# A change to a kernel

A Trainium2 kernel in raw Bass. Each change is traced through the code before it is run; then its result is given, and at the end why.

## The inputs

From the reference program:

~~~python
kernel_name = 'mk_macaron_d1_jaxref_r4_1f1334'
~~~

The reference program's inputs, by name, type and shape:

~~~text
L0_attn_x: float32 [8, 1024, 256]
L0_attn_Wa: float32 [256, 64]
L0_attn_ba: float32 [64]
L0_attn_Wb: float32 [256, 64]
L0_attn_bb: float32 [64]
L0_attn_Wc: float32 [256, 64]
L0_attn_bc: float32 [64]
L0_attn_Wd: float32 [256, 256]
L0_attn_bd: float32 [256]
L0_attn_Wy: float32 [64, 256]
L0_attn_by: float32 [256]
L0_ffn_ln_gamma: float32 [256]
L0_ffn_ln_beta: float32 [256]
L0_ffn_fc1_q: int32 [256, 1024]
L0_ffn_fc1_scales: float32 [2, 1024]
L0_ffn_fc1_bias: float32 [1024]
L0_ffn_fc2_q: int32 [1024, 256]
L0_ffn_fc2_scales: float32 [8, 256]
L0_ffn_fc2_bias: float32 [256]
~~~

## The kernel

This version passes the check below. Parts that the changes do not touch are left out, as marked.

~~~python
from contextlib import ExitStack
import concourse.bass as bass
from concourse import mybir
ALU = mybir.AluOpType
ACT = mybir.ActivationFunctionType
AX = mybir.AxisListType
F32 = mybir.dt.float32
F32R = mybir.dt.float32r
I32 = mybir.dt.int32
P = 128
TILE = 512
SUB = TILE // P
LAG = 4
WIDE = 4096.0
EPS = 1e-5
ZERO_POINT = 128.0
def macaron_kernel(nc, x, wa, ba, wb, bb, wc, bc, wd, bd, wy, by, gamma, beta,
                   q1, s1, b1, q2, s2, b2, out):
    B, S, D = x.shape
    N = wa.shape[1]
    F = q1.shape[1]
    NT = B * S // TILE
# ... lines 23 to 43 stand in the diff
    assert s1.shape[0] == KC and s2.shape[0] == FC
    x_view = x.rearrange("b s d -> (b s) d").rearrange("(t a p) d -> p t a d", p=P, a=SUB)
    out_view = out.rearrange("b s d -> (b s) d").rearrange("(t a p) d -> p t a d", p=P, a=SUB)
    R_S1, R_B1 = 0, KC * FC
    R_S2 = R_B1 + FC
    R_B2 = R_S2 + FC * KC
    R_GAMMA = R_B2 + KC
    R_BETA = R_GAMMA + KC
    R_AB = R_BETA + KC
    R_C = R_AB + 1
    ROWS = R_C + 1
    with ExitStack() as ctx:
        def sb(name, shape, dt=F32):
            return ctx.enter_context(nc.sbuf_tensor(name, shape, dt))
        def sem(name):
            return ctx.enter_context(nc.semaphore(name))
        resid = sb("resid", [P, NT, SUB, D])
        q1_int = sb("q1_int", [P, KC, F], I32)
# ... lines 62 to 73 stand in the diff
        wd_sb = sb("wd_sb", [P, KC, D])
        wc_parts = sb("wc_parts", [P, KC, 2, N], F32R)
        wy_hi = sb("wy_hi", [P, D], F32R)
        wy_lo = sb("wy_lo", [P, D], F32R)
        bias_parts = sb("bias_parts", [N, 2, D], F32R)
# ... lines 79 to 82 left out
        minus_half = sb("minus_half", [P, 2 * SUB])
        stats = sb("stats", [P, SUB, 6])
        mean_var = sb("mean_var", [P, SUB, 2])
        neg_mean = sb("neg_mean", [P, SUB])
        var_terms = sb("var_terms", [P, 2 * SUB])
        rstd = sb("rstd", [P, 2 * SUB])
        res_scale = sb("res_scale", [P, SUB])
        res_shift = sb("res_shift", [P, SUB])
        wait_holder = sb("wait_holder", [P, 1])
        silu_table = sb("silu_table", [P, 1])
        xhat = sb("xhat", [P, SUB, D])
        h_full = sb("h_full", [P, KC, TILE])
        h_hi = sb("h_hi", [P, 2, KC, TILE], F32R)
        h_lo = sb("h_lo", [P, 2, KC, TILE], F32R)
# ... lines 97 to 108 stand in the diff
        xn_hi, xn_lo = h_hi, h_lo
        a_sb, b_sb, c_sb = u_sb[0:N, :, :], y_sb[0:N, 0:2, :], g_full[0:N, :, :]
        drive, state = y_sb[0:N, 2:4, :], z_acc[0:N, 0, :, :]
        scratch = q1_int[:, :, :].bitcast(F32).rearrange("p k f -> p (k f)").rearrange("p (b n) -> p b n", n=TILE)
        c_part, c_sum, cs_full = (scratch[0:N, i, :] for i in range(3))
        cs_parts = sb("cs_parts", [P, 2, TILE], F32R)
        raw = resid[:, NT - 1, :, :].rearrange("p a d -> p (a d)")
        bias_raw = raw[0:N, 0:2 * D].rearrange("p (b d) -> p b d", b=2)
        wy_raw = raw[:, 2 * D:3 * D]
        wc_raw = raw[:, 3 * D:3 * D + KC * N].rearrange("p (k n) -> p k n", k=KC)
        ps_fc1 = ctx.enter_context(nc.psum_tensor("ps_fc1", [P, 2, KC, TILE], F32))
        ps_z = ctx.enter_context(nc.psum_tensor("ps_z", [P, 3, TILE], F32))
        ps_tr = ctx.enter_context(nc.psum_tensor("ps_tr", [P, TILE], F32))
# ... lines 122 to 135 left out
        rows_turned = sem("rows_turned")
        cols_ready = sem("cols_ready")
        q1_ready = sem("q1_ready")
# ... lines 139 to 146 stand in the diff
        flag_ready = sem("flag_ready")
        wide_full = sem("wide_full")
        wide_ready = sem("wide_ready")
# ... lines 150 to 155 left out
        terms_ready = sem("terms_ready")
        rstd_ready = sem("rstd_ready")
        res_terms = sem("res_terms")
        xhat_ready = sem("xhat_ready")
        resid_scaled = sem("resid_scaled")
        turned = sem("turned")
# ... lines 162 to 167 left out
        g_hi_ready = sem("g_hi_ready")
        g_ready = sem("g_ready")
        fc2_done = sem("fc2_done")
        z_added = [sem(f"z{n}_added") for n in range(KC)]
        back_done = sem("back_done")
# ... lines 173 to 187 left out
        mix_added = sem("mix_added")
        def col(r):
            return cols[:, r:r + 1]
# ... lines 191 to 213 stand in the diff
            tile(1, 1, 1, 2)
            with eng.Fori(0, PAIRS) as i:
                tile(2 * i + 2, 0, 2, 2)
# ... lines 217 to 224 left out
        def _(sp):
            sp.dma_start(resid[:, 0, :, :], x_view[:, 0, :, :]).then_inc(x_loaded[0], 16)
            sp.wait_ge(rows_zero, 1)
            small = [(s1.rearrange("k (c p) -> (k c) p", p=P), R_S1, KC * FC),
                     (b1.rearrange("(c p) -> c p", p=P), R_B1, FC),
                     (s2.rearrange("g (n p) -> (g n) p", p=P), R_S2, FC * KC),
                     (b2.rearrange("(n p) -> n p", p=P), R_B2, KC),
                     (gamma.rearrange("(k p) -> k p", p=P), R_GAMMA, KC),
# ... lines 233 to 242 stand in the diff
                sp.dma_start(dst, src.rearrange("(k p) n -> p k n", p=P)).then_inc(mixer_loaded, 16)
            sp.wait_ge(raw_zero, 1)
            for at in (0, N):
                sp.dma_start(wy_raw[at:at + N, :], wy).then_inc(mixer_loaded, 16)
            for at in (0, 32):
                for i, v in enumerate((by, bd)):
                    bias = v.rearrange("(a b n) -> a b n", a=1, b=1).broadcast_to([1, 2, D])
                    sp.dma_start(bias_raw[at + i:at + i + 1, :, :], bias).then_inc(mixer_loaded, 16)
            with sp.Fori(0, NT // 2 - 2) as i:
                for par in range(2):
                    sp.wait_ge(x_loaded[par], 16 * i + 16)
                    sp.dma_start(resid[:, 2 * i + (2 + par), :, :],
                                 x_view[:, 2 * i + (2 + par), :, :]).then_inc(x_loaded[par], 16)
            sp.wait_ge(mixer_ready, 1)
            for par in range(2):
                sp.wait_ge(x_loaded[par], 8 * NT - 16)
                sp.dma_start(resid[:, NT - 2 + par, :, :],
                             x_view[:, NT - 2 + par, :, :]).then_inc(x_loaded[par], 16)
            with sp.Fori(0, NT) as t:
                sp.wait_ge(ffn_added, 2 * t + (2 * NT + 2))
                sp.dma_start(out_view[:, t, :, :], resid[:, t, :, :]).then_inc(stored, 16)
            sp.wait_ge(stored, 16 * NT)
        @block.gpsimd
        def _(pool):
# ... lines 267 to 274 left out
            nc.gpsimd.memset(bias_raw, 0.0).then_inc(raw_zero, 1)
            for v, r, at in ((ba, R_AB, 0), (bb, R_AB, N), (bc, R_C, N)):
                pool.dma_start(rows[r:r + 1, at:at + N],
# ... lines 278 to 283 stand in the diff
                                            EPS * EPS, ALU.mult, ALU.add)
                nc.gpsimd.tensor_scalar(neg_mean[:, :], mean_var[:, :, 0], -1.0, 0.0, ALU.mult,
                                        ALU.add).then_inc(terms_ready, 1)
                pool.wait_ge(terms_ready, ln + 1)
                n = 2 * SUB if twice else SUB
                nc.gpsimd.tensor_tensor(rstd[:, 0:n], var_terms[:, 0:n], minus_half[:, 0:n],
                                        ALU.pow).then_inc(rstd_ready, 1)
            def normalise(ln, t, twice, blocks=range(SUB)):
                if blocks[0] == 0:
                    pool.wait_ge(rstd_ready, ln + 1)
                    wait(pool, turned, 2 * ln)
                at = SUB if twice else 0
                for a in blocks:
                    last = nc.gpsimd.tensor_scalar(xhat[:, a, :], resid[:, t, a, :], neg_mean[:, a:a + 1],
                                                   rstd[:, at + a:at + a + 1], ALU.add, ALU.mult)
                if blocks[-1] == SUB - 1:
                    last.then_inc(xhat_ready, 1)
            def h_low(ln, ff, par, c):
                pool.wait_ge(h_hi_ready, 2 * ff + (c + 1))
# ... lines 303 to 313 stand in the diff
                                        ALU.subtract).then_inc(xn_ready, 1)
            def cs_low(t, par):
                pool.wait_ge(cs_hi_ready, t + 1)
                pool.wait_ge(xhat_ready, t + (NT + 3))
                nc.gpsimd.tensor_tensor(cs_parts[N:2 * N, par, :], cs_full, cs_parts[0:N, par, :].bitcast(F32),
                                        ALU.subtract).then_inc(cs_lo_ready, 1)
                pool.wait_ge(cs_lo_ready, t + 1)
            def feed_forward(ff0, ln0):
# ... lines 322 to 354 stand in the diff
                    cs_low(t - 1, 1 - par)
                twice = behind < 2
                rsqrt(t + (NT + 2), twice)
                for c in range(KC):
                    if behind:
                        xn_low(t + 1, 1 - par, c)
                    else:
                        h_low(2 * NT, NT, 0, c)
                normalise(t + (NT + 2), 1 - behind if twice else t + 2, twice)
# ... lines 364 to 367 left out
        def _(act):
            act.dma_start(q1_int[:, :, :], q1.rearrange("(k p) f -> p k f", p=P)).then_inc(q1_loaded, 16)
            act.dma_start(q2_int[:, :, :], q2.rearrange("(g p) d -> p g d", p=P)).then_inc(q2_loaded, 16)
            act.wait_ge(consts_ready, 2)
            nc.scalar.activation(silu_table[:, :], minus_half[:, 0:1], ACT.Silu)
            act.wait_ge(q1_loaded, 16)
            nc.scalar.activation(q1_sb[:, :, :], q1_int[:, :, :], ACT.Copy, bias=-ZERO_POINT).then_inc(q1_ready, 1)
# ... lines 375 to 383 stand in the diff
                    act.wait_ge(turned, 2 * ln + (c + 1))
                    wait(act, h_ready, 2 * ff + (c - 1))
                    nc.scalar.activation(h_full[:, c, :], bank[:, :], ACT.Identity, bias=col(R_BETA + c),
                                         scale=col(R_GAMMA + c)).then_inc(turned_out, 1)
                if 1 in outs:
                    act.wait_ge(turned_out, 2 * ln + (c + 1))
                    wait(act, fc1_done, FC * ff - FC)
                    nc.scalar.activation(h_hi[:, par, c, :], h_full[:, c, :], ACT.Copy).then_inc(h_hi_ready, 1)
            def first_group(step, f):
                act.wait_ge(fc1_done, step + 1)
# ... lines 394 to 410 stand in the diff
                    act.wait_ge(turned, 2 * t + (2 * NT + c + 1))
                    nc.scalar.activation(xn[:, par, c, :], bank[:, :], ACT.Copy)
                if 1 in outs:
                    if type(t) is int and t < 2:
                        act.wait_ge(fc1_done, FC * (NT - 1 + t))
                    nc.scalar.activation(xn_hi[:, par, c, :], bank[:, :], ACT.Copy).then_inc(turned_out, 1)
            def feed_forward(ff0, ln0):
                def tile(t, par, before, behind):
# ... lines 419 to 443 stand in the diff
                nc.scalar.activation(a_sb[:, par, :], ps_ab[0:N, :], ACT.Sigmoid,
                                     bias=cols[0:N, R_AB:R_AB + 1]).then_inc(a_ready, 1)
                nc.scalar.activation(b_sb[:, par, :], ps_ab[N:2 * N, :], ACT.Identity,
                                     bias=cols[N:2 * N, R_AB:R_AB + 1]).then_inc(b_ready, 1)
                act.wait_ge(c_done, t + 1)
                nc.scalar.activation(c_part, ps_c[N:2 * N, :], ACT.Identity,
                                     bias=cols[N:2 * N, R_C:R_C + 1]).then_inc(c_part_ready, 1)
                for c in range(KC) if before else ():
                    if behind:
# ... lines 453 to 460 left out
                wait(act, mix_done, 2 * t - 2)
                nc.scalar.activation(cs_parts[0:N, par, :], cs_full, ACT.Copy).then_inc(cs_hi_ready, 1)
# ... lines 463 to 467 left out
        def _(dve):
            def statistics(t, blocks=range(SUB)):
                for a in blocks:
                    last = nc.vector.bn_stats(stats[:, a, :], resid[:, t, a, :])
                if blocks[-1] == SUB - 1:
                    last.then_inc(stats_done, 1)
            def variance(ln):
                dve.wait_ge(stats_done, ln + 1)
                wait(dve, terms_ready, ln)
                nc.vector.memset(wait_holder[:, :], 0.0)
                for a in range(SUB):
                    last = nc.vector.bn_aggr(mean_var[:, a, :], stats[:, a, :])
                last.then_inc(aggr_done, 1)
            def residual(ln, ff, t, blocks=range(SUB)):
                if blocks[0] == 0:
                    dve.wait_ge(xhat_ready, ln + 1)
                    nc.vector.tensor_scalar(res_scale[:, :], rstd[:, 0:SUB], 0.5, 1.0, ALU.mult, ALU.add)
                    nc.vector.scalar_tensor_tensor(out=res_shift[:, :], in0=mean_var[:, :, 0], scalar=-0.5,
                                                   in1=rstd[:, 0:SUB], op0=ALU.mult,
                                                   op1=ALU.mult).then_inc(res_terms, 1)
                    dve.wait_ge(res_terms, ff + 1)
                for a in blocks:
                    last = nc.vector.tensor_scalar(resid[:, t, a, :], resid[:, t, a, :], res_scale[:, a:a + 1],
                                                   res_shift[:, a:a + 1], ALU.mult, ALU.add)
                if blocks[-1] == SUB - 1:
                    last.then_inc(resid_scaled, 1)
            def second_group(step, f):
                dve.wait_ge(u_ready, step + 1)
                wait(dve, g_hi_ready, step - 3)
# ... lines 497 to 521 stand in the diff
                part = resid[:, t, 2 * half:2 * half + 2, :]
                nc.vector.scalar_tensor_tensor(out=part, in0=bank.rearrange("p (a d) -> p a d", a=2),
                                               scalar=0.25, in1=part, op0=ALU.mult,
                                               op1=ALU.add).then_inc(ffn_added, 1)
            def feed_forward(ff0, ln0):
                def tile(t, par, before, behind):
# ... lines 528 to 535 stand in the diff
                        if before or here:
                            add_group(*group, range(1, KC))
# ... lines 538 to 545 stand in the diff
                            t2, twice = (t + 2, True) if behind >= 2 else (1 - behind, False)
                            if f == STATISTICS_AT[0] and twice and ff0 == 0:
                                dve.wait_ge(x_loaded[par], 8 * t + (32 if par == 0 else 24))
                            if f in STATISTICS_AT:
# ... lines 550 to 557 stand in the diff
                    dve.wait_ge(x_loaded[0], 16)
# ... lines 559 to 580 stand in the diff
                nc.vector.tensor_scalar(ones[:, :], ident[0:N, :], 0.0, 1.0, ALU.mult, ALU.add)
                dve.wait_ge(mixer_loaded, 16 * 10)
# ... lines 583 to 586 left out
                nc.vector.tensor_tensor(wc_parts[:, :, 1, :], wc_raw, wc_parts[:, :, 0, :].bitcast(F32),
                                        ALU.subtract)
                nc.vector.tensor_tensor(wy_lo[:, :], wy_raw, wy_hi[:, :].bitcast(F32), ALU.subtract)
                nc.vector.tensor_tensor(bias_parts[32:34, :, :], bias_raw[32:34, :, :],
                                        bias_parts[32:34, :, :].bitcast(F32),
                                        ALU.subtract).then_inc(mixer_ready, 1)
            def add_mixer(t, par, half):
                dve.wait_ge(mix_done, 2 * t + (half + 1))
                part = resid[:, t, 2 * half:2 * half + 2, :]
                nc.vector.tensor_tensor(part, ps_mix[:, par, half, :].rearrange("p (a d) -> p a d", a=2), part,
                                        ALU.add).then_inc(mix_added, 1)
            def largest_of(i, q, ready, count):
                dve.wait_ge(ready, count)
                nc.vector.tensor_reduce(out=largest[:, i:i + 1], in_=q[:, :, :].bitcast(F32), axis=AX.XY,
                                        op=ALU.max, apply_absolute_value=True).then_inc(largest_found, 1)
            def find_width():
# ... lines 603 to 610 left out
                                        ALU.is_ge).then_inc(flag_ready, 1)
                dve.wait_ge(flag_ready, 1)
# ... lines 613 to 620 stand in the diff
                        dve.wait_ge(wide_full, i + 1)
                        nc.vector.tensor_tensor(low, whole.bitcast(F32), high.bitcast(F32),
                                                ALU.subtract).then_inc(wide_ready, 1)
            feed_forward(0, 0)
            def scan(t, par):
                dve.wait_ge(b_ready, t + 1)
                nc.vector.scalar_tensor_tensor(out=drive[:, par, :], in0=a_sb[:, par, :], scalar=1.0,
                                               in1=b_sb[:, par, :], op0=ALU.subtract,
                                               op1=ALU.mult).then_inc(drive_ready, 1)
                dve.wait_ge(drive_ready, t + 1)
                nc.vector.tensor_tensor_scan(state[:, par, :], a_sb[:, par, :], drive[:, par, :],
                                             state[:, 0, TILE - 1:TILE] if par else 0.0,
                                             ALU.mult, ALU.subtract).then_inc(state_ready, 1)
            def mixer_tile(t, par, before, behind):
                twice = behind < 2
                t2 = 1 - behind if twice else t + 2
                if before:
                    statistics(t2)
# ... lines 639 to 641 left out
                nc.vector.tensor_tensor(c_sum, ps_c[0:N, :], c_part, ALU.add).then_inc(c_sum_ready, 1)
                if before:
                    for half in range(2):
                        add_mixer(t - 1, 1 - par, half)
                dve.wait_ge(state_ready, t + 1)
# ... lines 647 to 654 stand in the diff
        def _(pe):
            pe.wait_ge(consts_ready, 1)
# ... lines 657 to 659 left out
            def turn(ln, c, bank=ps_tr, banks=1):
                pe.wait_ge(xhat_ready, ln + 1)
                wait(pe, turned_out, 2 * ln + (c - banks + 1))
                for a in range(SUB):
                    last = nc.tensor.transpose(bank[:, a * P:(a + 1) * P], xhat[:, a, c * P:(c + 1) * P],
                                               ident[:, :])
                last.then_inc(turned, 1)
            def products(out, pairs, start=True, stop=True):
                for i, (w, v) in enumerate(pairs):
                    last = nc.tensor.matmul(out, w, v, start=start and i == 0, stop=stop and i == len(pairs) - 1)
                return last
            def fc1(step, ff, f, par):
                if f == 0:
                    pe.wait_ge(h_ready, 2 * ff + 2)
                wait(pe, y_ready, step - 1)
                for k in range(KC):
                    last = products(ps_fc1[:, f % 2, k, :],
# ... lines 677 to 700 stand in the diff
                    at = (2 * half + a) * P
                    for n in range(KC):
                        last = nc.tensor.transpose(bank[:, a * D + n * P:a * D + (n + 1) * P],
                                                   z_acc[:, par, n, at:at + P], ident[:, :])
                last.then_inc(back_done, 1)
            def feed_forward(ff0, ln0):
                def tile(t, par, before, behind):
# ... lines 708 to 720 stand in the diff
                        if before and f in TURN_BACK_AT:
                            turn_back(ff - 1, 1 - par, TURN_BACK_AT.index(f),
                                      2 * ln + (4 if behind or ff0 == 0 else 2))
# ... lines 724 to 730 stand in the diff
                            pe.wait_ge(turned_out, 2 * NT + 2)
                            pe.wait_ge(y_ready, FC * NT - 1)
# ... lines 733 to 735 left out
                        turn(NT + 1, f)
                if ff0:
                    for half in range(2):
                        turn_back(end - 1, 1, half, 6 * NT, back_banks[half])
            def d_products(t, par, half):
# ... lines 741 to 743 left out
                for a in range(2):
                    at = (2 * half + a) * P
# ... lines 746 to 757 left out
            def wait_bank(bank):
                chunk, count = filled_before(bank, FC, 0, NT - 1, 1)
                pe.wait_ge(z_added[chunk], count)
            def mixer_tile(t, par, before, behind):
# ... lines 762 to 766 left out
                products(ps_ab, [(wab_sb[:, k, :], xn[:, par, k, :]) for k in range(KC)]).then_inc(ab_done, 1)
# ... lines 768 to 785 left out
                wait(pe, mix_added, 2 * t - 2)
# ... lines 787 to 796 left out
            for c in range(KC):
                turn(0, c, (ps_tr, ps_tr2)[c], 2)
            pe.wait_ge(largest_found, 3)
            nc.tensor.transpose(ps_z[0:1, 0, 0:P], largest[:, 2:3], ident[:, :]).then_inc(largest_turned, 1)
            pe.wait_ge(cols_ready, 1)
            pe.wait_ge(flag_ready, 1)
# ... lines 803 to 809 stand in the diff
                program()
_INS = ['L0_attn_x', 'L0_attn_Wa', 'L0_attn_ba', 'L0_attn_Wb', 'L0_attn_bb', 'L0_attn_Wc', 'L0_attn_bc',
# ... lines 812 to 830 left out
~~~

## The check

Each version is built for the chip and then run in the instruction-level simulator with its race detector on. The run must end, and the outputs must be finite and agree with the reference within bounds. A version can fail by a data race, a semaphore race, a deadlock, NaN or inf, wrong values, a read of memory that it has not written, or a refusal by the build. The simulator fills memory that was never written with NaN and refuses most reads of bytes that still belong to an earlier tile. The race detector takes semaphore waits and drains, with what follows from them, as order. Queue order serves between TensorE's matmuls and transposes, except in the row-tile case below; on another engine it does not order a compute instruction's write after an earlier compute instruction's read, whatever the distance. It also counts as data races, when nothing orders them, two engines on one PSUM bank and 32-partition quadrant, reads included; two matmuls from different row tiles of one tiling mode into one bank and quadrant; and two Pool instructions in which different Q7 cores both read or both write the same 16 partitions, the cores being counted from each operand's start partition. A wait on an engine's compute instruction covers its earlier compute instructions. Most reads of SBUF or PSUM bytes last written under another tensor's name are refused, padding included.

## Change 1, to the kernel above

~~~diff
--- before.py
+++ after.py
@@ -23,21 +23,19 @@
     KC = D // P
     FC = F // P
     PAIRS = (NT - 4) // 2
-    SCALED = (4, 3)
-    scaled_groups = (range(0, SCALED[0]), range(FC - SCALED[1], FC))
-    whole_groups = (range(SCALED[0], FC), range(0, FC - SCALED[1]))
-    SUMS = tuple(len(whole) + 1 for whole in whole_groups)
-    FIRST = (1, 0, 1, 1, 0, 0, 1, 0)
-    BANKS = (((1, 1, 1, 1, 2, 1, 1, 0), (0, 0, 2, 0, 0, 2, 2, 2)),
-             ((0, 0, 0, 0, 2, 0, 0, 1), (1, 1, 2, 1, 1, 2, 2, 2)))
-    STATISTICS_AT = (1, 2)
-    VARIANCE_AT = 2
-    RSQRT_AT = 3
-    NORMALISE_AT = ((4, 5), (5, 6))
-    RESIDUAL_AT = (7, 7)
-    TURN_AT = ((1, 3), (2, 4))
-    TURN_OUT_AT = ((1, 2, 3, 4), (2, 3, 4, 5))
-    LOWER_PART_AT = ((3, 4), (3, 5))
+    NATIVE = 2
+    SPLIT = FC - NATIVE
+    SUMS = SPLIT + 1
+    BANKS = (((1, 1, 2, 1, 0, 2, 1, 0), (0, 0, 0, 2, 1, 0, 2, 1)),
+             ((2, 2, 1, 2, 0, 1, 2, 0), (0, 0, 0, 1, 2, 0, 1, 2)))
+    RESIDUAL_AT = (4, 5)
+    STATISTICS_AT = (4, 5)
+    VARIANCE_AT = 5
+    RSQRT_AT = 6
+    NORMALISE_AT = (6, 7)
+    TURN_AT = (1, 3)
+    TURN_OUT_AT = (1, 2, 3, 4)
+    LOWER_PART_AT = (3, 5)
     TURN_BACK_AT = (5, 7)
     ADD_AT = (5, 7)
     assert KC == 2 and 2 * N == P and S == 2 * TILE and FC == 8 and NT % 2 == 0
@@ -62,12 +60,9 @@
         q2_int = sb("q2_int", [P, FC, D], I32)
         q1_sb = sb("q1_sb", [P, KC, F], F32R)
         q1_low = sb("q1_low", [P, KC, F], F32R)
-        whole_place = (slice(0, FC - SCALED[0]), slice(FC - SCALED[0], KC * FC - sum(SCALED)))
-        scaled_place = (slice(0, SCALED[0]), slice(SCALED[0], sum(SCALED)))
-        q2_sb = sb("q2_sb", [P, KC * FC - sum(SCALED), P], F32R)
-        q2_low = sb("q2_low", [P, KC * FC - sum(SCALED), P], F32R)
-        w2_hi = sb("w2_hi", [P, sum(SCALED), P], F32R)
-        w2_lo = sb("w2_lo", [P, sum(SCALED), P], F32R)
+        q2_sb = sb("q2_sb", [P, SPLIT, D], F32R)
+        q2_low = sb("q2_low", [P, SPLIT, D], F32R)
+        w2_full = sb("w2_full", [P, NATIVE, D])
         largest = sb("largest", [P, 4])
         wide_flag = sb("wide_flag", [1, 1], I32)
         wab_sb = sb("wab_sb", [P, KC, 2 * N])
@@ -97,12 +92,12 @@
         u_sb = sb("u_sb", [P, 2, TILE])
         y_sb = sb("y_sb", [P, 4, TILE])
         g_full = sb("g_full", [P, 2, TILE])
+        g_native = sb("g_native", [P, NATIVE, TILE])
         g_hi = sb("g_hi", [P, 4, TILE], F32R)
         g_lo = sb("g_lo", [P, 4, TILE], F32R)
         z_acc = sb("z_acc", [P, 2, KC, TILE])
-        s2_wide, w2_full = (z_acc[:, b, :, :].rearrange("p k (j d) -> p (k j) d", d=P)[:, 0:sum(SCALED), :]
-                            for b in range(2))
-        q2_groups = q2_int[:, :, :].rearrange("p g (n d) -> p g n d", n=KC)
+        s2_wide = z_acc[:, 0, :, :].rearrange("p k n -> p (k n)")[:, 0:NATIVE * D].rearrange(
+            "p (g d) -> p g d", g=NATIVE)
         assert FC * D == 2 * KC * TILE
         xn = q2_int[:, :, :].bitcast(F32).rearrange("p g d -> p (g d)")\
             .rearrange("p (b k n) -> p b k n", b=2, k=KC)
@@ -139,8 +134,6 @@
         q2_ready = sem("q2_ready")
         s2_loaded = sem("s2_loaded")
         w2_int_ready = sem("w2_int_ready")
-        w2_full_ready = sem("w2_full_ready")
-        w2_hi_ready = sem("w2_hi_ready")
         w2_ready = sem("w2_ready")
         largest_found = sem("largest_found")
         largest_turned = sem("largest_turned")
@@ -191,23 +184,25 @@
         def wait(eng, signal, count):
             if type(count) is not int or count > 0:
                 eng.wait_ge(signal, count)
-        def in_sum(g, n):
-            return g in scaled_groups[n]
-        def sum_ends(g, n):
-            return g == scaled_groups[n][-1]
-        def added_before(g, n):
-            return max(g - SCALED[0] + 1, 0) if n == 0 else min(g, FC - SCALED[1])
-        def groups_of(x, groups, n):
-            return x[:, groups[n][0]:groups[n][-1] + 1, n, :]
+        def native(g):
+            return g < NATIVE
+        def added_after(g):
+            return max(g - NATIVE + 2, 1)
+        def split_count(ff, g):
+            return SPLIT * ff + (g - NATIVE)
+        def split_slot(g, par):
+            return (g - NATIVE + SPLIT * par) % 4
+        def slot_free(step, g):
+            return 2 * step - (6 if g - 4 >= NATIVE else 2 * (FC - SPLIT) + 6)
         def bank_of(g, n, par):
             return ps_z[:, BANKS[par][n][g], :]
         def filled_before(bank, g, n, ff, par):
-            here = [(j, m) for j in range(FC) for m in (FIRST[j], 1 - FIRST[j])]
+            here = [(j, m) for j in range(FC) for m in range(KC)]
             before = here[:here.index((g, n))] if g < FC else here
             for back, uses, p in ((0, before, par), (1, here, 1 - par)):
                 for j, m in reversed(uses):
                     if BANKS[p][m][j] == bank:
-                        return m, SUMS[m] * (ff - back) + (added_before(j, m) + 1)
+                        return m, SUMS * (ff - back) + added_after(j)
         halves = (range(0, SUB // 2), range(SUB // 2, SUB))
         def over_tiles(eng, tile):
             tile(0, 0, 0, 2)
@@ -233,10 +228,8 @@
                      (beta.rearrange("(k p) -> k p", p=P), R_BETA, KC)]
             for src, r, n in small:
                 sp.dma_start(rows[r:r + n, :], src).then_inc(rows_loaded, 16)
-            for n in range(KC):
-                scales = s2[scaled_groups[n][0]:scaled_groups[n][-1] + 1, n * P:(n + 1) * P]
-                sp.dma_start(s2_wide[:, scaled_place[n], :], scales.rearrange("(o j) d -> o j d", o=1).broadcast_to(
-                    [P, SCALED[n], P])).then_inc(s2_loaded, 16)
+            sp.dma_start(s2_wide, s2[0:NATIVE, :].rearrange("(o g) d -> o g d", o=1).broadcast_to(
+                [P, NATIVE, D])).then_inc(s2_loaded, 16)
             sp.dma_start(resid[:, 1, :, :], x_view[:, 1, :, :]).then_inc(x_loaded[1], 16)
             for dst, src in ((wab_sb[:, :, 0:N], wa), (wab_sb[:, :, N:2 * N], wb), (wc_raw, wc),
                              (wd_sb[:, :, :], wd)):
@@ -278,6 +271,7 @@
                                v.rearrange("(a n) -> a n", a=1)).then_inc(mixer_rows_loaded, 16)
             def rsqrt(ln, twice):
                 pool.wait_ge(aggr_done, ln + 1)
+                wait(pool, xhat_ready, ln)
                 nc.gpsimd.tensor_scalar(var_terms[:, 0:SUB], mean_var[:, :, 1], EPS, 1.0, ALU.add, ALU.mult)
                 if twice:
                     nc.gpsimd.tensor_scalar(var_terms[:, SUB:2 * SUB], mean_var[:, :, 1], 1.0 + EPS,
@@ -303,11 +297,14 @@
                 wait(pool, fc1_done, FC * ff - FC)
                 nc.gpsimd.tensor_tensor(h_lo[:, par, c, :], h_full[:, c, :], h_hi[:, par, c, :].bitcast(F32),
                                         ALU.subtract).then_inc(h_ready, 1)
-            def g_low(step, slot):
+            def g_low(ff, g, par):
+                if native(g):
+                    return
+                step, slot = FC * ff + g, split_slot(g, par)
                 pool.wait_ge(g_hi_ready, step + 1)
-                wait(pool, fc2_done, 2 * step - 6)
-                nc.gpsimd.tensor_tensor(g_lo[:, slot % 4, :], g_full[:, slot % 2, :],
-                                        g_hi[:, slot % 4, :].bitcast(F32), ALU.subtract).then_inc(g_ready, 1)
+                wait(pool, fc2_done, slot_free(step, g))
+                nc.gpsimd.tensor_tensor(g_lo[:, slot, :], g_full[:, g % 2, :], g_hi[:, slot, :].bitcast(F32),
+                                        ALU.subtract).then_inc(g_ready, 1)
             def xn_low(t, par, c):
                 pool.wait_ge(turned_out, 2 * t + (2 * NT + c + 1))
                 nc.gpsimd.tensor_tensor(xn_lo[:, par, c, :], xn[:, par, c, :], xn_hi[:, par, c, :].bitcast(F32),
@@ -322,33 +319,34 @@
                 def tile(t, par, before, behind):
                     ff, ln = t + ff0, t + ln0
                     for f in range(FC):
-                        if before or f >= 1:
-                            g_low(FC * ff + (f - 1), f + 7)
-                        if behind >= 1 and f in LOWER_PART_AT[not before]:
-                            h_low(ln + 1, ff + 1, 1 - par, LOWER_PART_AT[not before].index(f))
-                        elif ff0 == 0 and f in LOWER_PART_AT[not before]:
-                            xn_low(0, 0, LOWER_PART_AT[not before].index(f))
+                        if f >= 1:
+                            g_low(ff, f - 1, par)
+                        elif before:
+                            g_low(ff - 1, FC - 1, 1 - par)
+                        if f in LOWER_PART_AT:
+                            if behind >= 1:
+                                h_low(ln + 1, ff + 1, 1 - par, LOWER_PART_AT.index(f))
+                            elif ff0 == 0:
+                                xn_low(0, 0, LOWER_PART_AT.index(f))
                         if behind >= 2 or ff0 == 0:
                             t2, twice = (t + 2, True) if behind >= 2 else (1 - behind, False)
                             if f == RSQRT_AT:
                                 rsqrt(ln + 2, twice)
-                            if f in NORMALISE_AT[not before]:
-                                normalise(ln + 2, t2, twice, halves[NORMALISE_AT[not before].index(f)])
+                            if f in NORMALISE_AT:
+                                normalise(ln + 2, t2, twice, halves[NORMALISE_AT.index(f)])
                 if ff0 == 0:
                     rsqrt(ln0, True)
                     normalise(ln0, 0, True)
                     for c in range(KC):
                         h_low(ln0, ff0, 0, c)
-                    pool.wait_ge(s2_loaded, 16 * KC)
-                    pool.wait_ge(w2_int_ready, KC)
-                    nc.gpsimd.tensor_tensor(w2_full, w2_full, s2_wide, ALU.mult).then_inc(w2_full_ready, 1)
                     rsqrt(ln0 + 1, True)
                     normalise(ln0 + 1, 1, True)
-                    pool.wait_ge(w2_hi_ready, 1)
-                    nc.gpsimd.tensor_tensor(w2_lo[:, :, :], w2_full, w2_hi[:, :, :].bitcast(F32),
-                                            ALU.subtract).then_inc(w2_ready, 1)
+                    pool.wait_ge(s2_loaded, 16)
+                    pool.wait_ge(w2_int_ready, 1)
+                    nc.gpsimd.tensor_tensor(w2_full[:, :, :], w2_full[:, :, :], s2_wide,
+                                            ALU.mult).then_inc(w2_ready, 1)
                 each_tile(tile)
-                g_low(FC * (ff0 + NT) - 1, 7)
+                g_low(ff0 + NT - 1, FC - 1, 1)
             feed_forward(0, 0)
             def mixer_tile(t, par, before, behind):
                 if before:
@@ -375,9 +373,8 @@
             act.wait_ge(rows_turned, 1)
             nc.scalar.activation(cols[:, :], ps_tr2[:, 0:ROWS], ACT.Copy).then_inc(cols_ready, 1)
             act.wait_ge(q2_loaded, 16)
-            for n in range(KC):
-                nc.scalar.activation(q2_sb[:, whole_place[n], :], groups_of(q2_groups, whole_groups, n),
-                                     ACT.Copy, bias=-ZERO_POINT).then_inc(q2_ready, 1)
+            nc.scalar.activation(q2_sb[:, :, :], q2_int[:, NATIVE:FC, :], ACT.Copy,
+                                 bias=-ZERO_POINT).then_inc(q2_ready, 1)
             act.wait_ge(cols_ready, 1)
             def affine(ln, ff, par, c, outs=(0, 1), bank=ps_tr):
                 if 0 in outs:
@@ -394,17 +391,23 @@
                 wait(act, y_ready, step - 1)
                 nc.scalar.activation(u_sb[:, f % 2, :], ps_fc1[:, f % 2, 0, :], ACT.Identity,
                                      bias=col(R_B1 + f), scale=col(R_S1 + f)).then_inc(u_ready, 1)
-            def first_sum(step, ff, par):
-                act.wait_ge(fc2_done, 2 * step + (1 + FIRST[SCALED[0] - 1]))
-                wait(act, back_done, 2 * ff - 2)
-                nc.scalar.activation(z_acc[:, par, 0, :], bank_of(SCALED[0] - 1, 0, par), ACT.Identity,
-                                     bias=col(R_B2)).then_inc(z_added[0], 1)
-            def silu(step, slot):
+            def first_sum(ff, par):
+                for n in range(KC):
+                    act.wait_ge(fc2_done, 2 * (FC * ff + (NATIVE - 1)) + (n + 1))
+                    wait(act, back_done, 2 * ff - 2)
+                    nc.scalar.activation(z_acc[:, par, n, :], bank_of(NATIVE - 1, n, par), ACT.Identity,
+                                         bias=col(R_B2 + n)).then_inc(z_added[n], 1)
+            def silu(ff, g, par):
+                step = FC * ff + g
                 act.wait_ge(y_ready, step + 1)
-                wait(act, g_ready, step - 1)
-                nc.scalar.activation(g_full[:, slot % 2, :], y_sb[:, slot % 4, :], ACT.Silu)
-                wait(act, fc2_done, 2 * step - 6)
-                nc.scalar.activation(g_hi[:, slot % 4, :], y_sb[:, slot % 4, :],
+                if native(g):
+                    wait(act, fc2_done, 2 * step - 14)
+                    nc.scalar.activation(g_native[:, g, :], y_sb[:, g % 4, :], ACT.Silu).then_inc(g_hi_ready, 1)
+                    return
+                wait(act, g_ready, split_count(ff, g) - 1)
+                nc.scalar.activation(g_full[:, g % 2, :], y_sb[:, g % 4, :], ACT.Silu)
+                wait(act, fc2_done, slot_free(step, g))
+                nc.scalar.activation(g_hi[:, split_slot(g, par), :], y_sb[:, g % 4, :],
                                      ACT.Silu).then_inc(g_hi_ready, 1)
             def turn_out(t, par, c, outs=(0, 1), bank=ps_tr):
                 if 0 in outs:
@@ -419,25 +422,25 @@
                     ff, ln = t + ff0, t + ln0
                     for f in range(FC):
                         first_group(FC * ff + f, f)
-                        if before or f >= 1:
-                            silu(FC * ff + (f - 1), f + 7)
-                        if behind and f in TURN_OUT_AT[not before]:
-                            c, rounded = divmod(TURN_OUT_AT[not before].index(f), 2)
-                            affine(ln + 1, ff + 1, 1 - par, c, (rounded,))
-                        elif ff0 == 0 and f in TURN_OUT_AT[not before]:
-                            c, rounded = divmod(TURN_OUT_AT[not before].index(f), 2)
-                            turn_out(0, 0, c, (rounded,))
-                        if f - LAG == SCALED[0] - 1:
-                            first_sum(FC * ff + (f - LAG), ff, par)
+                        if f >= 1:
+                            silu(ff, f - 1, par)
+                        elif before:
+                            silu(ff - 1, FC - 1, 1 - par)
+                        if f in TURN_OUT_AT:
+                            c, rounded = divmod(TURN_OUT_AT.index(f), 2)
+                            if behind:
+                                affine(ln + 1, ff + 1, 1 - par, c, (rounded,))
+                            elif ff0 == 0:
+                                turn_out(0, 0, c, (rounded,))
+                        if f - LAG == NATIVE - 1:
+                            first_sum(ff, par)
                 if ff0 == 0:
                     for c in range(KC):
                         affine(ln0, ff0, 0, c, bank=(ps_tr, ps_tr2)[c])
-                    for n in range(KC):
-                        nc.scalar.activation(w2_full[:, scaled_place[n], :],
-                                             groups_of(q2_groups, scaled_groups, n), ACT.Copy,
-                                             bias=-ZERO_POINT).then_inc(w2_int_ready, 1)
+                    nc.scalar.activation(w2_full[:, :, :], q2_int[:, 0:NATIVE, :], ACT.Copy,
+                                         bias=-ZERO_POINT).then_inc(w2_int_ready, 1)
                 over_tiles(act, tile)
-                silu(FC * (ff0 + NT) - 1, 7)
+                silu(ff0 + NT - 1, FC - 1, 1)
             feed_forward(0, 0)
             def mixer_tile(t, par, before, behind):
                 act.wait_ge(ab_done, t + 1)
@@ -497,25 +500,13 @@
                 nc.vector.scalar_tensor_tensor(out=y_sb[:, f % 4, :], in0=ps_fc1[:, f % 2, 1, :],
                                                scalar=col(R_S1 + FC + f), in1=u_sb[:, f % 2, :],
                                                op0=ALU.mult, op1=ALU.add).then_inc(y_ready, 1)
-            def add_group(step, ff, g, par, turns=range(KC)):
-                for turn in turns:
-                    n = abs(FIRST[g] - turn)
-                    if in_sum(g, n) and (n == 0 or not sum_ends(g, n)):
-                        continue
-                    dve.wait_ge(fc2_done, 2 * step + (turn + 1))
-                    z, bank, scale = z_acc[:, par, n, :], bank_of(g, n, par), col(R_S2 + KC * g + n)
-                    if added_before(g, n) == 0:
-                        wait(dve, back_done, 2 * ff - 2)
-                    else:
-                        dve.wait_ge(z_added[n], SUMS[n] * ff + added_before(g, n))
-                    if in_sum(g, n):
-                        op = nc.vector.tensor_tensor(z, bank, z, ALU.add)
-                    elif added_before(g, n) == 0:
-                        op = nc.vector.tensor_scalar(z, bank, scale, col(R_B2 + n), ALU.mult, ALU.add)
-                    else:
-                        op = nc.vector.scalar_tensor_tensor(out=z, in0=bank, scalar=scale, in1=z,
-                                                            op0=ALU.mult, op1=ALU.add)
-                    op.then_inc(z_added[n], 1)
+            def add_group(ff, g, par, parts=range(KC)):
+                for n in parts if not native(g) else ():
+                    dve.wait_ge(fc2_done, 2 * (FC * ff + g) + (n + 1))
+                    dve.wait_ge(z_added[n], SUMS * ff + (added_after(g) - 1))
+                    z = z_acc[:, par, n, :]
+                    nc.vector.scalar_tensor_tensor(out=z, in0=bank_of(g, n, par), scalar=col(R_S2 + KC * g + n),
+                                                   in1=z, op0=ALU.mult, op1=ALU.add).then_inc(z_added[n], 1)
             def add_ffn(ff, t, half, bank=back_banks[0]):
                 dve.wait_ge(back_done, 2 * ff + (half + 1))
                 dve.wait_ge(resid_scaled, ff + 1)
@@ -528,8 +519,7 @@
                     ff, ln = t + ff0, t + ln0
                     for f in range(FC):
                         here = f >= LAG
-                        group = (FC * ff + (f - LAG), ff if here else ff - 1, (f - LAG) % FC,
-                                 par if here else 1 - par)
+                        group = (ff if here else ff - 1, (f - LAG) % FC, par if here else 1 - par)
                         if before or here:
                             add_group(*group, range(1))
                         second_group(FC * ff + f, f)
@@ -538,8 +528,8 @@
                         if ff0 and not before and f == 0:
                             for half in range(2):
                                 add_mixer(NT - 1, 1, half)
-                        if behind >= 1 and f == 0:
-                            residual(ln + 1, ff + 1, t + 1, range(2, SUB))
+                        if behind >= 1 and f in RESIDUAL_AT:
+                            residual(ln + 1, ff + 1, t + 1, halves[RESIDUAL_AT.index(f)])
                         if ff0 == 0 and not before and f == 3:
                             prepare_mixer()
                         if behind >= 2 or ff0 == 0:
@@ -550,8 +540,6 @@
                                 statistics(t2, halves[STATISTICS_AT.index(f)])
                             if f == VARIANCE_AT:
                                 variance(ln + 2)
-                            if f == RESIDUAL_AT[not before] and twice:
-                                residual(ln + 2, ff + 2, t + 2, range(2))
                         if before and f in ADD_AT:
                             add_ffn(ff - 1, t - 1, ADD_AT.index(f))
                 if ff0 == 0:
@@ -559,22 +547,19 @@
                     statistics(0)
                     variance(ln0)
                     largest_of(0, q1_sb, q1_ready, 1)
-                    largest_of(1, q2_sb, q2_ready, KC)
+                    largest_of(1, q2_sb, q2_ready, 1)
                     find_width()
                     residual(ln0, ff0, 0)
                     dve.wait_ge(x_loaded[1], 16)
                     statistics(1)
                     variance(ln0 + 1)
-                    dve.wait_ge(w2_full_ready, 1)
-                    nc.vector.tensor_copy(w2_hi[:, :, :], w2_full).then_inc(w2_hi_ready, 1)
-                    residual(ln0 + 1, ff0 + 1, 1, range(2))
                 over_tiles(dve, tile)
                 end = ff0 + NT
                 if ff0 == 0:
                     statistics(2)
                     variance(NT + 2)
                 for f in range(LAG):
-                    add_group(FC * end + f - LAG, end - 1, FC + f - LAG, 1)
+                    add_group(end - 1, FC + f - LAG, 1)
                 for half in range(2):
                     add_ffn(end - 1, NT - 1, half, back_banks[half if ff0 else 0])
             def prepare_mixer():
@@ -613,8 +598,7 @@
                 wide = dve.value_load(wide_flag[0:1, 0:1], min_val=0, max_val=1)
                 with dve.If(wide > 0):
                     chunks = [(q1_low[:, k, :], q1_sb[:, k, :], q1_int[:, k, :]) for k in range(KC)]
-                    chunks += [(q2_low[:, whole_place[n], :], q2_sb[:, whole_place[n], :],
-                                groups_of(q2_groups, whole_groups, n)) for n in range(KC)]
+                    chunks += [(q2_low[:, :, :], q2_sb[:, :, :], q2_int[:, NATIVE:FC, :])]
                     for i, (low, high, whole) in enumerate(chunks):
                         nc.vector.tensor_scalar(whole.bitcast(F32), whole, -ZERO_POINT, None,
                                                 ALU.add).then_inc(wide_full, 1)
@@ -647,8 +631,8 @@
                 dve.wait_ge(c_ready, t + 1)
                 wait(dve, cs_lo_ready, t)
                 nc.vector.tensor_tensor(cs_full, c_sb[:, par, :], state[:, par, :], ALU.mult).then_inc(cs_ready, 1)
-                if twice:
-                    residual(t + (NT + 2), NT + t2, t2, range(2 if t2 else SUB))
+                if behind == 1:
+                    residual(t + (NT + 2), NT, 0)
             over_tiles(dve, mixer_tile)
             feed_forward(NT, 2 * NT)
         @block.tensor
@@ -677,24 +661,28 @@
                                     [(w[:, k, f * P:(f + 1) * P], h[:, par, k, :])
                                      for w in q1_parts for h in (h_hi, h_lo)])
                 last.then_inc(fc1_done, 1)
-            def fc2(step, ff, g, par):
-                if type(step) is int and step == 0:
-                    pe.wait_ge(w2_ready, 1)
-                pe.wait_ge(g_ready, step + 1)
-                for n in (FIRST[g], 1 - FIRST[g]):
-                    scaled = in_sum(g, n)
-                    first = not scaled or g == scaled_groups[n][0]
-                    if first:
+            def fc2(ff, g, par):
+                if native(g):
+                    if type(ff) is int and ff == 0 and g == 0:
+                        pe.wait_ge(w2_ready, 1)
+                    pe.wait_ge(g_hi_ready, FC * ff + (g + 1))
+                else:
+                    pe.wait_ge(g_ready, split_count(ff, g) + 1)
+                for n in range(KC):
+                    if g == 0 or not native(g):
                         chunk, count = filled_before(BANKS[par][n][g], g, n, ff, par)
                         wait(pe, z_added[chunk], count)
-                    parts, groups, place = ((w2_hi, w2_lo), scaled_groups, scaled_place) if scaled else \
-                        (q2_parts, whole_groups, whole_place)
-                    at = place[n].start + g - groups[n][0]
-                    products(bank_of(g, n, par), [(w[:, at, :], v[:, g % 4, :]) for w in parts for v in (g_hi, g_lo)],
-                             start=first, stop=not scaled or sum_ends(g, n)).then_inc(fc2_done, 1)
+                    at = slice(n * P, (n + 1) * P)
+                    if native(g):
+                        last = nc.tensor.matmul(bank_of(g, n, par), w2_full[:, g, at], g_native[:, g, :],
+                                                start=g == 0, stop=g == NATIVE - 1)
+                    else:
+                        last = products(bank_of(g, n, par), [(w[:, g - NATIVE, at], v[:, split_slot(g, par), :])
+                                                             for w in q2_parts for v in (g_hi, g_lo)])
+                    last.then_inc(fc2_done, 1)
             def turn_back(ff, par, half, turns, bank=back_banks[0]):
                 for n in range(KC):
-                    pe.wait_ge(z_added[n], SUMS[n] * ff + SUMS[n])
+                    pe.wait_ge(z_added[n], SUMS * ff + SUMS)
                 pe.wait_ge(turned_out, turns)
                 wait(pe, ffn_added, 2 * ff + (half if bank is back_banks[0] else 0))
                 for a in range(2):
@@ -708,13 +696,14 @@
                     ff, ln = t + ff0, t + ln0
                     for f in range(FC):
                         fc1(FC * ff + f, ff, f, par)
-                        if before or f >= LAG:
-                            fc2(FC * ff + (f - LAG), ff if f >= LAG else ff - 1, (f - LAG) % FC,
-                                par if f >= LAG else 1 - par)
-                        if (behind or ff0 == 0) and f in TURN_AT[not before]:
-                            if f == TURN_AT[not before][0]:
+                        if f >= LAG:
+                            fc2(ff, f - LAG, par)
+                        elif before:
+                            fc2(ff - 1, FC + f - LAG, 1 - par)
+                        if (behind or ff0 == 0) and f in TURN_AT:
+                            if f == TURN_AT[0]:
                                 wait(pe, ffn_added, 2 * ff - 2)
-                            turn(ln + 1, TURN_AT[not before].index(f))
+                            turn(ln + 1, TURN_AT.index(f))
                         if ff0 and not before and f == 0:
                             y_products(NT - 1, 1)
                             pe.wait_ge(mix_added, 2 * NT)
@@ -724,7 +713,7 @@
                 over_tiles(pe, tile)
                 end = ff0 + NT
                 for f in range(LAG):
-                    fc2(FC * end + f - LAG, end - 1, FC + f - LAG, 1)
+                    fc2(end - 1, FC + f - LAG, 1)
                     if ff0 == 0 and f < 2:
                         if f == 0:
                             pe.wait_ge(mixer_ready, 1)
@@ -803,7 +792,7 @@
             wide = pe.value_load(wide_flag[0:1, 0:1], min_val=0, max_val=1)
             with pe.If(wide > 0):
                 q1_parts, q2_parts = (q1_sb, q1_low), (q2_sb, q2_low)
-                pe.wait_ge(wide_ready, 2 * KC)
+                pe.wait_ge(wide_ready, KC + 1)
                 program()
             with pe.Else():
                 q1_parts, q2_parts = (q1_sb,), (q2_sb,)
~~~

### Trace

1. Hunks in order.
- Constants: NATIVE=2, SPLIT=6, SUMS=7; new BANKS over the three ps_z banks; new `*_AT` slots, no longer split by `before`.
- Buffers: q2_sb/q2_low become [P,6,D]; w2_hi/w2_lo go; w2_full gets its own F32 tensor; g_native is added; s2_wide is z_acc[:,0], first 512 floats.
- Semaphores: w2_full_ready and w2_hi_ready go.
- Helpers: split_count, split_slot, slot_free, added_after, filled_before.
- SP: one s2 DMA.
- Pool: rsqrt waits xhat_ready; g_low, slots, w2 preamble.
- ACT: q2 conversion, first_sum for both n, silu, affine timing.
- DVE: add_group, residual at f=4,5, statistics at 4,5, preamble, wide chunks, mixer residual.
- PE: fc2, turn_back counts, turn slots, wide_ready count 3.

2. Setup bytes. ACT writes w2_full from `q2_int[:, 0:NATIVE, :]`; Pool waits `s2_loaded, 16` (one DMA) and `w2_int_ready, 1` (one increment), multiplies, and raises w2_ready. PE waits for it at ff=0, g=0. The DMA source [1,2,256] broadcasts to [P,2,256], matching s2_wide. z_acc[:,0] is next written by first_sum after fc2_done, which follows w2_ready. Every byte is written before its read.

3. Legality of the native matmul. `w2_full[:, g, at]` is F32 [128,128] and g_native is F32 [128,512], so the output is one 2 KiB bank. The kernel already runs F32 pairs in `products(ps_ab, [(wab_sb..., xn...)])`. The accumulation uses start at g=0 and stop at g=1. By the Trainium skill's PSUM page, a second start in that bank would clear the group's bits. Par 0 uses bank 1 (n=0) and bank 0 (n=1) for both g=0 and g=1; par 1 uses 2 and 0. No other ps_z matmul falls between them, and fc1 has other banks.

4. Are banks refilled too early? Par 0, as (g: n0,n1): 0:1,0; 1:1,0; 2:2,0; 3:1,2; 4:0,1; 5:2,0; 6:1,2; 7:0,1.
- (2,1) bank 0 waits z_added[1] ≥ 7ff+1, from first_sum.
- (3,0) bank 1 waits z_added[0] ≥ 7ff+1.
- (3,1) waits z0 ≥ 7ff+2; (4,0) z1 ≥ 7ff+2; (5,1) z0 ≥ 7ff+4; (7,1) z0 ≥ 7ff+6.
- Next tile, par 1: (0,0) bank 2 waits z1 ≥ 7ff+6; (0,1) bank 0 waits z0 ≥ 7ff+7; (2,0) bank 1 waits z1 ≥ 7ff+7.

Each count is that of the last reader. At ff=0 the backward counts are 0 or less and are skipped; the earlier use of `ps_z[0:1, 0, 0:P]` is closed by `pe.wait_ge(flag_ready, 1)`.

5. Does PE hang on these? (2,1) is issued at f=6; first_sum is issued by ACT at f=5 and needs fc2 of g=1, issued at PE f=5. ACT's preceding silu(4) needs y of f=4 and g_ready ≥ 6ff+1 (g_low(2), Pool f=3). DVE adds g=2 at f=6; PE needs that sum at f=7. No cycle appears.

6. z_added[n] has two incrementing engines. Could first_sum(ff,1) increment before DVE's g=7 sum of ff-1? fc2(0) and fc2(1) only establish z1 ≥ 7(ff-1)+6, so the banks alone do not order it. ACT at f=5 runs silu(ff,4) first, waiting for y of f=4. DVE issues that second_group after the f=3 add of (g=7, n=1), and a wait covers earlier instructions. Ordered. Counts: first_sum 1, g=2 waits 1 and makes 2, g=7 makes 7 = SUMS; turn_back waits 7ff+7.

7. Slots. Par 0 g=2..7 uses g_hi slots 0,1,2,3,0,1; par 1 uses 2,3,0,1,2,3. The earlier user for g=6,7 is four steps back, giving 2*step-6. For g=2..5 it is six steps back across the native pair, giving 2*step-10; slot_free yields both. g_native is reused after eight steps: 2*step-14, matching. g_full: g=2 has k=6ff, the previous even group is g=6 with k=6ff-2, and the wait for k-1 covers it. g_ready rises 6 per ff and fc2 waits `split_count + 1`. g_hi_ready still rises 8 per ff, so `wait(dve, g_hi_ready, step - 3)` still protects y_sb.

8. Layer-norm state. residual(ln+1) now reads rstd and mean_var at f=4.
- Is rstd overwritten first? Pool's rsqrt(ln+2) at f=6 waits aggr_done from variance at f=5, which DVE issues after both residual halves. Closed.
- mean_var is rewritten by DVE itself, and queue order is not enough there; `dve.wait_ge(res_terms, ff + 1)` at f=4 closes it.
- neg_mean and rstd against the earlier normalise: the new `wait(pool, xhat_ready, ln)` orders them.
- res_scale rewrite: the next residual waits xhat_ready, which follows variance, which was issued after the last residual.

9. stats: bn_stats at f=4 against the earlier bn_aggr read. With behind ≥ 1 the residual's xhat_ready wait at f=4 comes first. In tile NT-1 of the first pass there is no residual, but PE's turn at f=1 waits xhat_ready and its later fc1 reaches DVE through u_ready. For `statistics(2)` after the loop, DVE's g=3 add at f=7 waits z_added raised by its own f=6 add, issued after variance at f=5. Covered.

10. Residual coverage. Tile 0 is done in the preamble; tiles 1..NT-1 at t=0..NT-2; the second pass's tile 0 in the mixer under `behind == 1` (t=NT-2, ln=2NT, ff=NT). Tile 1 follows at second-pass t=0, with rstd of 2NT+1 still live until f=6. res_terms and resid_scaled rise once per ff. add_ffn(ff-1) needs resid_scaled ≥ ff, met one tile earlier.

11. Turn timing. PE turns at f=1,3; ACT affine at 1,2,3,4; Pool h_low at 3,5: each follows its producer. turn_back at f=5 waits turned_out 2ln+4, reached at ACT f=3. normalise at f=6 waits turned 2ln+4, reached at PE f=3. In second-pass tile 0, turn at f=1 follows `pe.wait_ge(mix_added, 2 * NT)`. Tile 0's statistics at f=4 come after prepare_mixer at f=3.

12. Wide branch: three chunks give wide_full 1..3 and wide_ready 3 = KC+1. The native part of q2_int is untouched. xn overwrites q2_int only after turned, which follows w2_ready through PE.

13. Space: the touched tensors go from 16384 to 18432 bytes per partition, 2 KiB more. The total cannot be formed, as some allocations are not printed. Mixer lines left out might hold counts, but some of the sums they could lean on (fc2_done, turned_out, ffn_added) keep their totals.

14. No fault was found. The riskiest new access is first_sum of n=1, closed by silu's `act.wait_ge(y_ready, step + 1)`, with residual at f=4 next, closed by the res_terms wait and aggr_done. The forecast is a pass; the remaining risk lies in left-out lines and space.

Verdict before the run: it passes the check (chance of passing: 85 in 100).

### Result

The version passed the check. It also gave the right result on a Trainium2 chip.

## Why change 1 passed

A near version failed with a data race:

~~~text
RaceCondition: Single-core race (core 0)
WRITE(neg_mean) without proper synchronization with prior op READ(neg_mean) which is Pool instruction #281, but this WRITE is only synchronized with Pool instructions through #280.
Prior Instruction I-744 :  PL TensorScalarPtr wait:S[turned]>=34 out=[dt.float32@xhat_set:[[1024, 128], [1, 256]]] in=[dt.float32@resid_set+1024:[[16384, 128], [1, 256]], dt.float32@neg_mean_set:[[4, 128], [1, 1]], dt.float32@rstd_set:[[8, 128], [1, 1]]] op0=AluOpType.add reverse0=False op1=AluOpType.mult reverse1=False apply_transpose=False is_tensor_scalar_addr=False is_scalar_tensor_tensor=False is_tensor_tensor_scan=False negate_second_output=False 
[cut]
~~~

From that version to this one:

~~~diff
--- before.py
+++ after.py
@@ -272,4 +272,5 @@
             def rsqrt(ln, twice):
                 pool.wait_ge(aggr_done, ln + 1)
+                wait(pool, xhat_ready, ln)
                 nc.gpsimd.tensor_scalar(var_terms[:, 0:SUB], mean_var[:, :, 1], EPS, 1.0, ALU.add, ALU.mult)
                 if twice:
~~~

The change moves `normalise` from f=4,5 to f=6,7, and that breaks an order the passing kernel had in the last first-pass tile. There `normalise(NT + 1, 1, ...)` reads neg_mean, and the next writer is `rsqrt(NT + 2)` in the mixer. No residual stands between them: after the loop DVE runs `statistics(2)` and `variance(NT + 2)`, so aggr_done says nothing of xhat.

Before, the final silu waited `g_ready, step - 1`, which covers g_low of g=5, issued at Pool f=6, after `normalise` at f=4,5. The final g_low waited for that silu, so Pool had passed `normalise`. Now silu's wait `split_count(ff, g) - 1` still covers g=5, but that g_low precedes the first `normalise` instruction at f=6.

The near version's message fits: the read carries `turned>=34`, hence ln=17, and tile 1 of NT=16; the read is #281, block 0 of that `normalise`. The order reaches #280, likely the `ALU.pow` of `rsqrt(NT + 1)`, which Pool issues after that g_low and whose `rstd_ready` the `normalise` itself waits for. The writer is cut off, but in the printed code only `rsqrt` writes neg_mean, and the next call is `rsqrt(NT + 2)`.

The added `wait(pool, xhat_ready, ln)` asks for 18, which `normalise(17)` raises on its last block. The deciding rule is the check's: queue order outside TensorE does not order a write after an earlier read. This version also ran correctly on the chip; no chip run of the near one is shown.

The trace in hindsight. The forecast was right. Step 8 decided it: "the new `wait(pool, xhat_ready, ln)` orders them". It did not locate the one place that needs it, the passage from the last first-pass tile to the mixer, and step 14 ranked other accesses as riskier.

Step 10 is false in "met one tile earlier": `resid_scaled` reaches ff in tile ff-2, while add_ffn(ff-1) runs in tile ff, so two tiles earlier. Step 11's "reached at ACT f=3" does not hold for the last first-pass tile: there `turn_out` raises turned_out only with its second output, so the count is reached at f=4, still ahead of turn_back at f=5. Recounted and right: the bank waits in step 4, the slots and counts in step 7, and 16384 to 18432 bytes in step 13.

Step 13 left the total space and the unprinted mixer counts open; the pass settles both for the build and simulator.

To carry over. When a Pool read of a small per-tile operand moves later in the tile, find its next writer in the first and last tiles and at the change of phase, and check that some wait there covers the read itself; an instruction issued just before it does not.
